# A change to a kernel

A Trainium2 kernel in raw Bass. Each change is traced through the code before it is run; then its result is given, and at the end why.

## The inputs

From the reference program:

~~~python
kernel_name = 'mk_flamingo_gated_d1_seqx_r8_f01f62'
~~~

The reference program's inputs, by name, type and shape:

~~~text
x: float32 [4, 256, 256]
fside_BxS2xS2_0: float32 [4, 256, 256]
ctx_1024: float32 [4, 256, 128]
g_xattn: float32 [1]
g_ffn: float32 [1]
L0_ffn_expert_wealth: float32 [8]
L0_ffn_conf_W: float32 [8, 256]
L0_ffn_conf_b: float32 [8]
L0_ffn_base_gate: float32 [256, 896]
L0_ffn_base_up: float32 [256, 896]
L0_ffn_base_down: float32 [896, 256]
L0_ffn_gate_A: float32 [8, 256, 64]
L0_ffn_gate_B: float32 [8, 64, 896]
L0_ffn_up_A: float32 [8, 256, 64]
L0_ffn_up_B: float32 [8, 64, 896]
L0_ffn_down_A: float32 [8, 896, 64]
L0_ffn_down_B: float32 [8, 64, 256]
~~~

## The kernel

This version passes the check below. Parts that the changes do not touch are left out, as marked.

~~~python
from contextlib import ExitStack
import concourse.bass as bass
from concourse import mybir
ALU = mybir.AluOpType
ACT = mybir.ActivationFunctionType
F32 = mybir.dt.float32
F32R = mybir.dt.float32r
I32 = mybir.dt.int32
U32 = mybir.dt.uint32
BF16 = mybir.dt.bfloat16
AX_X = mybir.AxisListType.X
P = 128
EPS = 1e-6
LN_EPS = 1e-5
QMAX = 127.0
ROUND = 1.5 * 2.0 ** 23
BIG = 3.0e38
GE = 1
def pair_tiles(pairs, groups):
    return (pairs + groups * (P - 1)) // P
def products_of(m):
    def split_product(outs, hi, lo, whi, wlo, first, last):
        n = len(outs)
        for i in range(n):
            m.matmul(outs[i], hi, whi[i], start=first, stop=False, skip_group_check=True)
        for i in range(n):
            m.matmul(outs[i], hi, wlo[i], start=False, stop=False, skip_group_check=True)
        for i in range(n):
            ins = m.matmul(outs[i], lo, whi[i], start=False, stop=last, skip_group_check=True)
        return ins
    return split_product
def build(nc, x, fside, ctxw, g_xattn, g_ffn, wealth, conf_W, conf_b,
          base_gate, base_up, base_down, gate_A, gate_B, up_A, up_B, down_A, down_B, xn, gun, yg, out):
    NB, S, H = x.shape
    I2 = ctxw.shape[2]
    E, _, R = gate_A.shape
    I = base_gate.shape[1]
    ER = E * R
    SCALING = 16.0 / 64.0
    TB = S // P
    NT = NB * TB
    HC, EC, IC = H // P, ER // P, I // P
    IH = I // 2
    K = 2
    NG = K * NT
    PAIRS = NG * P
    G = E // GE
    GR = GE * R
    PT = pair_tiles(PAIRS, G)
# ... lines 50 to 52 left out
    xa_rows = nc.dram_tensor("projected", [NB * S * E, P], F32, kind="Internal").ap()
    stack = ExitStack()
    with stack:
        def sem(name):
            return stack.enter_context(nc.semaphore(name))
        def sb(name, shape, dt=F32, scope=stack):
            return scope.enter_context(nc.sbuf_tensor(name, shape, dt))
        def ps(name, shape, dt=F32, scope=stack):
            return scope.enter_context(nc.psum_tensor(name, shape, dt))
# ... lines 62 to 68 left out
        RING, RW = 4, 512
# ... lines 70 to 83 left out
        with part1:
            def s1(name, shape, dt=F32):
                return sb(name, shape, dt, part1)
# ... lines 87 to 154 left out
            with quant:
# ... lines 156 to 159 left out
                early = ExitStack()
                with early:
                    confT = sb("confT", [E, NB, S], F32, early)
                atrow = sb("atrow", [P, NG, P], BF16, quant)
        part2 = ExitStack()
        with part2:
            def s2(name, shape, dt=F32):
                return sb(name, shape, dt, part2)
            xin = s2("xin", [P, 2, P])
            xz_hi = s2("xz_hi", [P, 2, P], F32R)
            zT, xaT_hi = xz_hi[:, 0, :], xz_hi[:, 1, :]
            xaT_lo = s2("xaT_lo", [P, P], F32R)
            WBe_hi = s2("WBe_hi", [P, I], F32R)
            WBe_lo = s2("WBe_lo", [P, I], F32R)
            gb = s2("gb", [P, I])
            hbuf = s2("hbuf", [P, I])
            hT_hi = s2("hT_hi", [P, IC, P], F32R)
            hT_lo = s2("hT_lo", [P, IC, P], F32R)
            zb = s2("zb", [P, 2, R])
            yb = s2("yb", [P, H])
            WdB_hi = s2("WdB_hi", [P, E, H], F32R)
            WdB_lo = s2("WdB_lo", [P, E, H], F32R)
            bin_ = s2("bin", [P, 2, 2, I])
        base_scope.close()
        wd_scope = ExitStack()
        with wd_scope:
            Wd_hi = sb("Wd_hi", [P, IC, H + GR], F32R, wd_scope)
            Wd_lo = sb("Wd_lo", [P, IC, H + GR], F32R, wd_scope)
        part3 = ExitStack()
        with part3:
            yr = sb("yr", [P, K, NT, H], F32, part3)
        psum = ExitStack()
        with psum:
            A = [ps(f"bank{i}", [P, 512], F32, psum) for i in range(8)]
        X2 = [A[3], A[4], A[5], A[7]]
        psum = ExitStack()
        with psum:
            Ab = [ps(f"bankb{i}", [P, 1024], BF16, psum) for i in range(8)]
        psum = ExitStack()
# ... lines 199 to 201 left out
            pT = ps("pT", [P, 2, 512], F32, psum)
# ... lines 203 to 232 left out
        d_xin, d_y = [sem("d_xin0"), sem("d_xin1")], sem("d_y")
        d_bin = [sem("d_bin0"), sem("d_bin1")]
        s_gadd, s_uadd = sem("s_gadd"), sem("s_uadd")
        s_xzT, s_xzhi, s_xalo, s_WBe = sem("s_xzT"), sem("s_xzhi"), sem("s_xalo"), sem("s_WBe")
        s_exp, s_silu, s_h = sem("s_exp"), sem("s_silu"), sem("s_h")
        s_hT, s_hhi, s_hlo = sem("s_hT"), sem("s_hhi"), sem("s_hlo")
        s_Wd = sem("s_Wd")
        s_down, s_zc, s_zlo, s_y, s_yc = sem("s_down"), sem("s_zc"), sem("s_zlo"), sem("s_y"), sem("s_yc")
# ... lines 241 to 244 left out
        def view(n):
            return raw[:, n % RING, :]
        def add(moves, hi, lo, width):
            chunks.append((moves, hi, lo, width))
        def add_rows(source, hi, lo):
            for i in range(2):
                cols = slice(i * IH, (i + 1) * IH)
                add([(view(len(chunks))[:, 0:IH], source[:, cols])], hi[:, cols], lo[:, cols], IH)
# ... lines 253 to 260 left out
        CH_A = len(chunks)
# ... lines 262 to 266 left out
        CH_B = len(chunks)
# ... lines 268 to 270 left out
        CH_1 = len(chunks)
        for c0 in range(0, IC, 2):
            c1 = min(c0 + 2, IC)
            w = (c1 - c0) * H
            add([(view(len(chunks))[:, 0:w].rearrange("p (c h) -> p c h", h=H),
                  base_down[c0 * P:c1 * P, :].rearrange("(c p) h -> p c h", p=P))],
                Wd_hi[:, c0:c1, 0:H], Wd_lo[:, c0:c1, 0:H], w)
        CH_2 = len(chunks)
        for e in range(0, E, 2):
            to = view(len(chunks)).rearrange("p (e h) -> p e h", e=2)
            src = down_B[e:e + 2].rearrange("e r h -> r e h")
            add([(to[0:R], src), (to[R:P], src)], WdB_hi[:, e:e + 2, :], WdB_lo[:, e:e + 2, :], 2 * H)
        NCH = len(chunks)
        landed = []
        for n in range(NCH):
            landed.append((landed[n - RING] if n >= RING else 0) + 16 * len(chunks[n][0]))
        ITEMS = 3 * NT
        def item(n):
            return (n // 2, n % 2) if n < 2 * NT else (n - 2 * NT, 2)
        pZ, pX = pT[:, 1, 0:P], pT[:, 1, P:2 * P]
        def results(b, k):
            g0 = (k * NT + TB * b) * P
            return yg[g0:g0 + TB * P, :].rearrange("(t p) h -> p t h", p=P)
        def factors_bank(b, w):
            return A[4] if b == 0 and w == 1 else A[b]
        block = stack.enter_context(nc.Block())
        @block.sync
        def _(sp):
            xv = x.rearrange("b (j p) h -> p (b j) h", p=P)
            for b in range(NB):
                sp.dma_start(xs_all[:, 2 * b:2 * b + 2, :], xv[:, 2 * b:2 * b + 2, :]).then_inc(d_x[b], 16)
            for n, (moves, _, _, _) in enumerate(chunks):
                if n >= RING:
                    sp.wait_ge(s_wlo, n - RING + 1)
                for dst, src in moves:
                    sp.dma_start(dst, src).then_inc(d_raw[n % RING], 16)
            sp.wait_ge(d_y, 16 * PT)
            for b in range(NB):
                for k in range(K):
# ... lines 310 to 316 left out
        def _(pool):
# ... lines 318 to 339 left out
            def split_lo(n):
                _, hi, lo, width = chunks[n]
                src = raw[:, n % RING, 0:width]
                if n >= CH_1:
                    src = src.rearrange("p (c h) -> p c h", h=H)
                pool.wait_ge(s_whi, n + 1)
                g.tensor_tensor(lo, src, hi, ALU.subtract).then_inc(s_wlo, 1)
            lo_done = [0]
            def lo(count):
                for _ in range(count):
                    split_lo(lo_done[0])
                    lo_done[0] += 1
            def spread(n, factors):
                return (diag[:, 0:n, :], ident[:, :].unsqueeze(1).to_broadcast([P, n, P]), factors.unsqueeze(2).to_broadcast([P, n, P]),
                        ALU.mult)
# ... lines 355 to 393 left out
            def gather(j):
                if j >= 2:
                    pool.wait_ge(s_xzT, j - 1)
                g.indirect_dma_start(out=xin[:, j % 2, :], out_offset=None, in_=xa_rows,
                                     in_offset=bass.IndirectOffsetOnAxis(ap=xrow[:, j:j + 1], axis=0)).then_inc(d_xin[j % 2], 16)
            def gather_base(j):
                if j >= 2:
                    pool.wait_ge(s_gadd, j - 1)
                    pool.wait_ge(s_uadd, j - 1)
                g.indirect_dma_start(out=bin_[:, j % 2].rearrange("p a i -> p (a i)"), out_offset=None, in_=gun,
                                     in_offset=bass.IndirectOffsetOnAxis(ap=tok[:, j:j + 1], axis=0)).then_inc(d_bin[j % 2], 16)
            def scatter(j):
                pool.wait_ge(s_yc, j + 1)
                g.indirect_dma_start(out=yg, out_offset=bass.IndirectOffsetOnAxis(ap=dest[:, j:j + 1], axis=0),
                                     in_=yb[:, :], in_offset=None).then_inc(d_y, 16)
            pool.wait_ge(s_plan, 1)
            pool.wait_ge(s_share, 3)
            pool.wait_ge(s_made, ITEMS)
            for i in range(3):
                pool.wait_ge(d_bn[i], 16 * ITEMS // 3)
            for j in range(2):
                gather(j)
                gather_base(j)
            lo(NCH - CH_2)
            for j in range(2, PT + 3):
                if j < PT:
                    gather(j)
                    gather_base(j)
                if j >= 3:
                    scatter(j - 3)
            for b in range(0, NB, 2):
                pool.wait_ge(s_out1, TB * (b + 1))
                pool.wait_ge(s_second, b // 2 + 1)
                bt = slice(TB * b, TB * (b + 1))
                g.tensor_tensor(xs_all[:, bt, :], xs_all[:, bt, :], yr[:, 1, bt, :], ALU.add).then_inc(s_sum[b], 1)
        @block.scalar
        def _(act):
            a = nc.scalar
            wv = fside.rearrange("b (j p) h -> p b j h", p=P)
# ... lines 433 to 441 left out
            a.dma_start(gin[:, 1:2], g_ffn.rearrange("(a e) -> a e", a=1).to_broadcast([P, 1])).then_inc(d_small, 16)
            def split(count, end=CH_1):
                for _ in range(count):
                    if done[0] >= end:
                        break
                    n = done[0]
                    _, hi, _, width = chunks[n]
                    src = raw[:, n % RING, 0:width]
                    if n >= CH_1:
                        src = src.rearrange("p (c h) -> p c h", h=H)
                    act.wait_ge(d_raw[n % RING], landed[n])
                    a.copy(hi, src).then_inc(s_whi, 1)
                    done[0] += 1
            done = [0]
# ... lines 456 to 461 left out
            def integers(b, clip, read, made, to, frm):
                act.wait_ge(clip, b + 1)
                if b >= 2:
                    act.wait_ge(read, b - 1)
                a.activation(to, frm, ACT.Identity, bias=rounder[:, 1:2]).then_inc(made, 1)
            def row_copy(b, made, used, copied):
                act.wait_ge(made, b + 1)
                if b >= 2:
                    act.wait_ge(used, b - 1)
                a.copy(wrow[:, b % 2, :], A[6 + b % 2][:, 0:S]).then_inc(copied, 1)
            act.wait_ge(s_rounder, 2)
            a.activation(warm[:, :], ones[:, 0:1], ACT.Silu).then_inc(s_warm, 1)
# ... lines 474 to 496 left out
            for step in range(NB + 2):
# ... lines 498 to 506 left out
                if 0 <= b < NB:
                    act.wait_ge(s_q2Tp, b + 1)
                    if b >= 2:
                        act.wait_ge(s_mm2, b - 1)
                    a.copy(q2T[:, b % 2], Ab[b % 2][:, 0:2 * S].rearrange("p (a s) -> p a s", a=2)).then_inc(s_q2T, 1)
                    row_copy(b, s_cbc, s_deq2, s_crow)
                    if b < 2:
                        split(2)
            def x2_hi(b):
                act.wait_ge(s_x2Tp, b + 1)
                a.copy(x2T_hi[:, b].rearrange("p c s -> p (c s)"), X2[b][:, :]).then_inc(s_x2hi, 1)
            act.wait_ge(s_q2i, NB)
            for b in range(NB):
# ... lines 520 to 539 left out
            def base_out(t):
                item_out(2 * t)
                item_out(2 * t + 1)
            x2_hi(NB - 1)
            base_out(0)
            for b in range(NB):
                act.wait_ge(s_confT, b + 1)
                a.copy(confT[:, b, :], A[6 - b % 2][0:E, 0:S]).then_inc(s_confTc, 1)
            act.wait_ge(s_logit, 1)
            a.activation(bids[:, :, :], bids[:, :, :], ACT.Sigmoid).then_inc(s_sig, 1)
            split(2)
            base_out(1)
            split(2)
            base_out(2)
            act.wait_ge(s_dif, 1)
            a.activation(share[:, 0, :], dif[:, :], ACT.Sigmoid).then_inc(s_share, 1)
            a.activation(share[:, 1, :], dif[:, :], ACT.Sigmoid, scale=-1.0).then_inc(s_share, 1)
            for t in range(3, NT):
                split(3)
                base_out(t)
            split(CH_1)
            for t in range(NT):
                item_out(2 * NT + t)
                if t < CH_2 - CH_1:
                    split(1, CH_2)
            a.activation(warm[:, :], gates[:, 0:1], ACT.Silu).then_inc(s_warm, 1)
            act.wait_ge(s_plan, 1)
            act.wait_ge(s_share, 3)
            act.wait_ge(s_made, ITEMS)
            for i in range(3):
                act.wait_ge(d_bn[i], 16 * ITEMS // 3)
            def xz_hi_copy(j, z=True, xa=True):
                act.wait_ge(s_xzT, j + 3)
                if xa and not (isinstance(j, int) and j == -2):
                    act.wait_ge(s_exp, j + 2)
                if z and not (isinstance(j, int) and j == 1):
                    act.wait_ge(s_y, j - 1)
                part = slice(0 if z else P, 2 * P if xa else P)
                a.copy(xz_hi[:, :, :].rearrange("p a q -> p (a q)")[:, part], pT[:, 1, part]).then_inc(s_xzhi, 1)
            def expert(j):
                src = gid[0:1, j:j + 1] if isinstance(j, int) else gid[0:1, bass.ds(j, 1)]
                return act.value_load(src, min_val=0, max_val=E - 1)
            def stage_B(j, i, e):
                if isinstance(j, int) and j == 0:
                    act.wait_ge(s_wlo, CH_B)
                else:
                    act.wait_ge(s_exp, j)
                to, w = ((WBe_hi, WB_hi), (WBe_lo, WB_lo))[i]
                a.copy(to[:, :], w[:, bass.ds(e, 1), :].rearrange("p a i -> p (a i)")).then_inc(s_WBe, 1)
            def stage_dA(j, i, e):
                if isinstance(j, int) and j == 0:
                    act.wait_ge(s_wlo, CH_2)
                else:
                    act.wait_ge(s_down, j)
                to, w = ((Wd_hi, WdA_hi), (Wd_lo, WdA_lo))[i]
                a.copy(to[:, :, H:H + GR], w[:, :, bass.ds(e, 1), :].rearrange("p c a r -> p c (a r)")).then_inc(s_Wd, 1)
            def silu(j):
                act.wait_ge(s_gadd, j + 1)
                a.activation(gb[:, :], gb[:, :], ACT.Silu).then_inc(s_silu, 1)
            def h_hi(j, half, first=False):
                act.wait_ge(s_hT, 2 * j + half + 1)
                if not first:
                    act.wait_ge(s_down, j)
                lo_, hi_ = ((0, 4), (4, IC))[half]
                a.copy(hT_hi[:, lo_:hi_, :].rearrange("p c q -> p (c q)"), pT[:, half, 0:(hi_ - lo_) * P]).then_inc(s_hhi, 1)
            def tile(j, first=False, ahead=2):
                h_hi(j, 0, first)
                h_hi(j, 1, first)
                e = expert(j + 2) if ahead == 2 else None
                if ahead == 2:
                    stage_B(j + 2, 0, e)
                if ahead >= 1:
                    silu(j + 1)
                xz_hi_copy(j, not first, ahead == 2)
                if ahead == 2:
                    stage_B(j + 2, 1, e)
                if ahead >= 1:
                    e = expert(j + 1)
                    stage_dA(j + 1, 0, e)
                    stage_dA(j + 1, 1, e)
            e = expert(0)
            stage_B(0, 0, e)
            stage_B(0, 1, e)
            xz_hi_copy(-2, z=False)
            stage_dA(0, 0, e)
            stage_dA(0, 1, e)
            split(NCH - CH_2, NCH)
            e = expert(1)
            stage_B(1, 0, e)
            silu(0)
            xz_hi_copy(-1, z=False)
            stage_B(1, 1, e)
            tile(0, first=True)
            tile(1)
            with act.Fori(2, PT - 2) as j:
                tile(j)
            tile(PT - 2, ahead=1)
            tile(PT - 1, ahead=0)
            xz_hi_copy(PT, xa=False)
            for b in range(0, NB, 2):
                act.wait_ge(d_rows[b][1], 16)
                for t in range(TB * b, TB * (b + 1)):
                    ins = a.activation(yr[:, 1, t, :], yr[:, 1, t, :], ACT.Copy, scale=share[:, 1, t:t + 1])
                ins.then_inc(s_second, 1)
        @block.vector
        def _(dve):
            v = nc.vector
            chains = [0]
            s_chain = sem("s_chain")
            def link(ins):
                ins.then_inc(s_chain, 1)
                chains[0] += 1
                dve.wait_ge(s_chain, chains[0])
# ... lines 653 to 658 left out
            link(ins)
            v.tensor_scalar(mv[:, :, 1], mv[:, :, 1], LN_EPS, None, ALU.add).then_inc(s_var, 1)
            for b in range(NB):
                dve.wait_ge(s_wT, b + 1)
                v.tensor_reduce(amx[:, 1, b, :], A[4 + b][:, :].rearrange("p (c s) -> p c s", c=HC), AX_X, ALU.max,
                                apply_absolute_value=True).then_inc(s_wamax, 1)
            dve.wait_ge(s_std, 1)
            v.reciprocal(rstd[:, :], rstd[:, :]).then_inc(s_rstd, 1)
            dve.wait_ge(s_rstd, 1)
            for t in range(NT):
                v.tensor_scalar(q1[:, t % TB, t // TB, :], xs_all[:, t, :], mv[:, t, 0:1], rstd[:, t:t + 1],
                                ALU.subtract, ALU.mult).then_inc(s_xn, 1)
            for b in range(NB):
                dve.wait_ge(s_xT1, b + 1)
                v.tensor_reduce(amx[:, 0, b, :], A[b][:, :].rearrange("p (c s) -> p c s", c=HC), AX_X, ALU.max,
                                apply_absolute_value=True).then_inc(s_xamax, 1)
            dve.wait_ge(s_xamax, NB)
            dve.wait_ge(s_wamax, NB)
            v.tensor_scalar(amx[:, :, :, :], amx[:, :, :, :], EPS, None, ALU.max).then_inc(s_srs, 1)
            dve.wait_ge(s_srs, 1)
            v.reciprocal(tmp8[:, :, :], amx[:, 1]).then_inc(s_srs, 1)
            dve.wait_ge(s_srs, 2)
            v.tensor_tensor(tmp8[:, :, :], amx[:, 0], tmp8[:, :, :], ALU.mult).then_inc(s_ratio, 1)
            for b in range(NB):
                dve.wait_ge(s_cT, b // 2 + 1)
                v.tensor_reduce(amx2[:, 1, b:b + 1], A[6 + b // 2][:, (b % 2) * S:(b % 2 + 1) * S], AX_X, ALU.max,
                                apply_absolute_value=True).then_inc(s_camax, 1)
            dve.wait_ge(s_sq, 1)
            v.tensor_scalar(s_rs[:, 1], s_rs[:, 1], EPS, None, ALU.max).then_inc(s_srs, 1)
            dve.wait_ge(s_srs, 3)
            v.reciprocal(s_rs[:, 0], s_rs[:, 1]).then_inc(s_srs, 1)
            dve.wait_ge(s_srs, 4)
            def smooth(b):
                dve.wait_ge(s_xn, NT)
                dve.wait_ge(d_w[b], 16)
                for w in range(2):
                    dve.wait_ge(s_bc, 2 * b + 1 + w if b == 0 else 2 * b + 2)
                    qv = q1[:, 2 * w:2 * w + 2, b, :]
                    v.tensor_tensor(qv, qv, factors_bank(b, w)[:, w * H:(w + 1) * H].unsqueeze(1).to_broadcast([P, 2, H]), ALU.mult).then_inc(s_smooth, 1)
                dve.wait_ge(s_smooth, 2 * b + 2)
                v.tensor_reduce(am1[:, b, :], q1[:, :, b, :], AX_X, ALU.max, apply_absolute_value=True).then_inc(s_am1, 1)
                dve.wait_ge(s_am1, b + 1)
                scales(am1[:, b, :], inv1[:, b, :], sc1[:, b, :], s_inv1, b)
            def scales(am, inv, sc, s_inv, b):
                link(v.tensor_scalar(am, am, EPS, None, ALU.max))
                v.tensor_scalar(sc, am, 1.0 / QMAX, None, ALU.mult)
                link(v.reciprocal(inv, am))
                v.tensor_scalar(inv, inv, QMAX, None, ALU.mult).then_inc(s_inv, 1)
            def clip1(b):
                dve.wait_ge(s_scaled, 4 * b + 4)
                qf = q1[:, :, b, :]
                v.tensor_scalar(qf, qf, ROUND + QMAX, ROUND - QMAX, ALU.min, ALU.max).then_inc(s_clip, 1)
            def q1T_copy(b):
                dve.wait_ge(s_q1Tp, b + 1)
                if b >= 2:
                    dve.wait_ge(s_mm1, b - 1)
                v.tensor_copy(q1T[:, b % 2].rearrange("p a c s -> p (a c s)"), Ab[b % 2][:, :]).then_inc(s_q1T, 1)
            def deq1(b):
                dve.wait_ge(s_mm1, b + 1)
                dve.wait_ge(s_wrow, b + 1)
                if b >= 2:
                    dve.wait_ge(s_a, b - 1)
                for j in range(TB):
                    ins = v.scalar_tensor_tensor(out=hq[:, b % 2, j, :], in0=A[4 + b % 2][:, j * S:(j + 1) * S],
                                                 scalar=sc1[:, b, j:j + 1], in1=wrow[:, b % 2, :], op0=ALU.mult, op1=ALU.mult)
                ins.then_inc(s_deq1, 1)
# ... lines 725 to 744 left out
            def smooth2(b):
                dve.wait_ge(s_bc2, b + 1)
                dve.wait_ge(d_c, 16 * NB)
                link(v.tensor_tensor(q2[:, b].rearrange("p (w j) q -> p w j q", w=2), q2[:, b].rearrange("p (w j) q -> p w j q", w=2),
                                     A[b][:, 0:2 * I2].rearrange("p (w q) -> p w q", w=2).unsqueeze(2).to_broadcast([P, 2, 2, I2]),
                                     ALU.mult))
                link(v.tensor_reduce(am2[:, b, :], q2[:, b], AX_X, ALU.max, apply_absolute_value=True))
                scales(am2[:, b, :], inv2[:, b, :], sc2[:, b, :], s_inv2, b)
                dve.wait_ge(s_inv2, b + 1)
                v.tensor_scalar(sc2g[:, b, :], sc2[:, b, 0:2], gates[:, 0:1], None, ALU.mult).then_inc(s_sc2g, 1)
            dve.wait_ge(s_a, NB)
            dve.wait_ge(s_gate, 1)
            def clip2(b):
                dve.wait_ge(s_scaled2, 4 * b + 4)
                qf = q2[:, b].rearrange("p i h -> p (i h)")
                v.tensor_scalar(qf, qf, ROUND + QMAX, ROUND - QMAX, ALU.min, ALU.max).then_inc(s_clip2, 1)
            def x1_norm(b):
                dve.wait_ge(s_std2, b + 1)
                rs = rstd2[:, TB * b:TB * (b + 1)]
                link(v.reciprocal(rs, rs))
                for t in range(TB * b, TB * (b + 1)):
                    v.tensor_scalar(q1[:, t % TB, t // TB, :], xs_all[:, t, :], mv2[:, t, 0:1], rstd2[:, t:t + 1],
                                    ALU.subtract, ALU.mult).then_inc(s_x2, 1)
            def x2_lo(b):
                dve.wait_ge(s_x2hi, b + 1)
                v.tensor_tensor(x2T_lo[:, b].rearrange("p c s -> p (c s)"), X2[b][:, :],
                                x2T_hi[:, b].rearrange("p c s -> p (c s)"), ALU.subtract).then_inc(s_x2lo, 1)
            def x1_rows(b):
                dve.wait_ge(s_mm2, b + 1)
# ... lines 774 to 789 left out
                vs = mv2[:, TB * b:TB * (b + 1), 1]
                v.tensor_scalar(vs, vs, LN_EPS, None, ALU.add).then_inc(s_var2, 1)
            for step in range(NB + 5):
                if step < NB:
# ... lines 794 to 800 left out
                if step == 5:
                    dve.wait_ge(s_cWTp, 1)
                    pc = A[2][:, 0:HC * E].rearrange("p (c e) -> p c e", c=HC)
                    link(v.tensor_copy(cWT_hi[:, :, :], pc))
                    v.tensor_tensor(cWT_lo[:, :, :], pc, cWT_hi[:, :, :], ALU.subtract).then_inc(s_cWT, 1)
                if 0 <= step - 5:
                    x2_lo(step - 5)
            def row(r):
                return rows[:, r, :].unsqueeze(1).to_broadcast([P, NT, E])
            def per_tile(ap):
                return ap.unsqueeze(2).to_broadcast([P, NT, E])
# ... lines 812 to 818 left out
            for k in range(K):
# ... lines 820 to 827 left out
                else:
                    v.tensor_tensor(dif[:, :], best[:, 0, :], best[:, 1, :], ALU.subtract).then_inc(s_dif, 1)
            pick_ = pick[:, :, :, :].rearrange("p k t e -> p (k t) e")
            v.tensor_copy(pickb[:, :, :], pick_).then_inc(s_pickb, 1)
# ... lines 832 to 837 left out
            CNT = NG * G
            def floor_of(out_, in_, plus):
                link(v.tensor_scalar(out_, in_, 1.0 / P, plus - 0.5 + 0.5 / P, ALU.mult, ALU.add))
                link(v.tensor_scalar(out_, out_, ROUND, ROUND, ALU.add, ALU.subtract))
# ... lines 842 to 875 left out
            dve.wait_ge(s_share, 2)
            v.tensor_scalar(share[:, :, :], share[:, :, :], gates[:, 1:2], None, ALU.mult).then_inc(s_share, 1)
            dve.wait_ge(s_plan, 1)
            dve.wait_ge(s_share, 3)
            for i in range(3):
                dve.wait_ge(d_bn[i], 16 * ITEMS // 3)
            def xa_lo(j):
                dve.wait_ge(s_xzhi, j + 1)
                v.tensor_tensor(xaT_lo[:, :], pX, xaT_hi[:, :], ALU.subtract).then_inc(s_xalo, 1)
            def halves(ap):
                return ap.rearrange("p (a i) -> p a i", a=2)
            def g_add(j, slot):
                dve.wait_ge(s_exp, j + 1)
                dve.wait_ge(d_bin[slot], 8 * j + (16, 8)[slot])
                if not (isinstance(j, int) and j == 0):
                    dve.wait_ge(s_h, j)
                v.tensor_tensor(halves(gb[:, :]), pG[:, :, 0:IH], halves(bin_[:, slot, 0, :]), ALU.add).then_inc(s_gadd, 1)
            def u_add(j, slot):
                if not (isinstance(j, int) and j == 0):
                    dve.wait_ge(s_hT, 2 * j)
                v.tensor_tensor(halves(hbuf[:, :]), pU[:, :, 0:IH], halves(bin_[:, slot, 1, :]), ALU.add).then_inc(s_uadd, 1)
            def h_mul(j):
                dve.wait_ge(s_silu, j + 1)
                dve.wait_ge(s_uadd, j + 1)
                v.tensor_tensor(hbuf[:, :], hbuf[:, :], gb[:, :], ALU.mult).then_inc(s_h, 1)
            def h_lo(j, half):
                dve.wait_ge(s_hhi, 2 * j + half + 1)
                lo_, hi_ = ((0, 4), (4, IC))[half]
                v.tensor_tensor(hT_lo[:, lo_:hi_, :].rearrange("p c q -> p (c q)"), pT[:, half, 0:(hi_ - lo_) * P],
                                hT_hi[:, lo_:hi_, :].rearrange("p c q -> p (c q)"), ALU.subtract).then_inc(s_hlo, 1)
            def z_copy(j, par, first=False):
                dve.wait_ge(s_down, j + 1)
                if not first:
                    dve.wait_ge(s_xzT, j + 3)
                v.tensor_scalar(zb[:, :, :], pY[par][:, H:H + GR].unsqueeze(1).to_broadcast([P, 2, R]), SCALING, None,
                                ALU.mult).then_inc(s_zc, 1)
            def z_lo(j):
                dve.wait_ge(s_xzhi, j + 4)
                v.tensor_tensor(zT[R:P, :], pZ[R:P, :], zT[R:P, :], ALU.subtract).then_inc(s_zlo, 1)
            def y_copy(j, par, first=False):
                dve.wait_ge(s_y, j + 1)
                if not first:
                    dve.wait_ge(d_y, 16 * j)
                v.tensor_copy(yb[:, :], pY[par][:, 0:H]).then_inc(s_yc, 1)
            def tile(j, par, first=False, second=False, ahead=2):
                if not first:
                    z_copy(j - 1, 1 - par, second)
                h_lo(j, 0)
                h_lo(j, 1)
                if ahead >= 1:
                    g_add(j + 1, 1 - par)
                    u_add(j + 1, 1 - par)
                if not first:
                    z_lo(j - 1)
                if ahead == 2:
                    xa_lo(j + 2)
                if ahead >= 1:
                    h_mul(j + 1)
                if not first:
                    y_copy(j - 1, 1 - par, second)
            xa_lo(0)
            g_add(0, 0)
            u_add(0, 0)
            xa_lo(1)
            h_mul(0)
            tile(0, 0, first=True)
            tile(1, 1, second=True)
            with dve.Fori(2, PT - 3, 2) as j:
                tile(j, 0)
                tile(j + 1, 1)
            tile(PT - 3, 0)
            tile(PT - 2, 1, ahead=1)
            tile(PT - 1, 0, ahead=0)
            z_copy(PT - 1, 0)
            z_lo(PT - 1)
            y_copy(PT - 1, 0)
            for b in range(NB):
                dve.wait_ge(d_rows[b][0], 16)
                for t in range(TB * b, TB * (b + 1)):
                    v.scalar_tensor_tensor(out=xs_all[:, t, :], in0=yr[:, 0, t, :], scalar=share[:, 0, t:t + 1],
                                           in1=xs_all[:, t, :], op0=ALU.mult, op1=ALU.add).then_inc(s_out1, 1)
                if b % 2:
                    dve.wait_ge(d_rows[b][1], 16)
                    for t in range(TB * b, TB * (b + 1)):
                        dve.wait_ge(s_out1, t + 1)
# ... lines 961 to 964 left out
        def _(pe):
# ... lines 966 to 989 left out
            for b in range(NB):
                for w in range(2):
                    pe.wait_ge(s_diag, 2 * b + w + 1)
                    m.matmul(factors_bank(b, w)[:, w * H:(w + 1) * H], ones[:, :], diag[:, 2 * w:2 * w + 2, :].rearrange("p a q -> p (a q)"),
                             start=True, stop=True).then_inc(s_bc, 1)
            pe.wait_ge(s_camax, NB)
            def products1(b):
                pe.wait_ge(s_q1T, b + 1)
                if b >= 2:
                    pe.wait_ge(s_deq1, b - 1)
                for j in range(TB):
                    for c in range(HC):
                        ins = m.matmul(A[4 + b % 2][:, j * S:(j + 1) * S], q1T[:, b % 2, 0, c, j * P:(j + 1) * P],
                                       q1T[:, b % 2, 1, c, :], start=(c == 0), stop=(c == HC - 1))
                ins.then_inc(s_mm1, 1)
            for b in range(NB):
# ... lines 1006 to 1017 left out
                if b >= 2:
                    pe.wait_ge(s_wrow, b - 1)
                m.matmul(A[6 + b % 2][:, 0:S], ones[:, :], diag[:, 0:2, :].rearrange("p a q -> p (a q)"), start=True, stop=True).then_inc(s_wbc, 1)
            products1(NB - 1)
            pe.wait_ge(s_wrow, NB)
# ... lines 1023 to 1028 left out
            for b in range(NB):
                pe.wait_ge(s_diag2, b + 1)
                m.matmul(A[b][:, 0:2 * I2], ones[:, :], diag[:, 0:2, :].rearrange("p a q -> p (a q)"), start=True, stop=True).then_inc(s_bc2, 1)
            def products2(b):
                pe.wait_ge(s_q2T, b + 1)
                if b >= 2:
                    pe.wait_ge(s_deq2, b - 1)
                for j in range(TB):
                    ins = m.matmul(A[4 + b % 2][:, j * H:(j + 1) * H], q2T[:, b % 2, 0, j * P:(j + 1) * P], q2T[:, b % 2, 1, :],
                                   start=True, stop=True)
                ins.then_inc(s_mm2, 1)
            for b in range(NB):
# ... lines 1041 to 1049 left out
                if b >= 2:
                    pe.wait_ge(s_crow, b - 1)
                m.matmul(A[6 + b % 2][:, 0:S], ones[:, :], diag[:, 0:2, :].rearrange("p a q -> p (a q)"), start=True, stop=True).then_inc(s_cbc, 1)
            products2(NB - 1)
            pe.wait_ge(d_small, 80)
# ... lines 1055 to 1059 left out
            def logits(b):
                if b >= 2:
                    pe.wait_ge(s_confTc, b - 1)
                else:
                    pe.wait_ge(s_cWT, 1)
                for c in range(HC):
                    ins = split_product([A[6 - b % 2][0:E, 0:S]], cWT_hi[:, c, :], cWT_lo[:, c, :],
                                        [x2T_hi[:, b, c, :]], [x2T_lo[:, b, c, :]], c == 0, c == HC - 1)
                ins.then_inc(s_confT, 1)
            def x2_T(b):
                if b == 3:
                    pe.wait_ge(s_crow, NB)
                elif b >= 1:
                    pe.wait_ge(s_deq2, NB - 2 + b)
                pe.wait_ge(s_x2, TB * (b + 1))
                for c in range(HC):
                    for j in range(TB):
                        ins = m.transpose(X2[b][:, c * S + j * P:c * S + (j + 1) * P], q1[:, j, b, c * P:(c + 1) * P], ident[:, :])
                ins.then_inc(s_x2Tp, 1)
# ... lines 1079 to 1099 left out
            def base(t):
                products(2 * t)
                products(2 * t + 1)
# ... lines 1103 to 1108 left out
            for b in range(NB):
                pe.wait_ge(s_x2lo, max(b + 1, 3) if b % 2 else b + 1)
                logits(b)
            pe.wait_ge(s_confTc, NB)
# ... lines 1113 to 1120 left out
            CNT = NG * G
# ... lines 1122 to 1141 left out
            pe.wait_ge(s_plan, 1)
            def expert(j):
                src = gid[0:1, j:j + 1] if isinstance(j, int) else gid[0:1, bass.ds(j, 1)]
                return pe.value_load(src, min_val=0, max_val=E - 1)
            def xa_T(j, par):
                pe.wait_ge(d_xin[par], 8 * j + (16, 8)[par])
                return m.transpose(pX, xin[:, par, :], ident[:, :])
            def expand(j):
                pe.wait_ge(s_xalo, j + 1)
                pe.wait_ge(s_WBe, 2 * (j + 1))
                if not (isinstance(j, int) and j == 0):
                    pe.wait_ge(s_gadd, j)
                    pe.wait_ge(s_uadd, j)
                for i in range(2):
                    cols = slice(i * IH, (i + 1) * IH)
                    for k, (x_, w_) in enumerate(((xaT_hi, WBe_hi), (xaT_hi, WBe_lo), (xaT_lo, WBe_hi))):
                        m.matmul(pG[:, i, 0:IH], x_[0:R, :], w_[0:R, cols], start=(k == 0), stop=(k == 2))
                        ins = m.matmul(pU[:, i, 0:IH], x_[R:P, :], w_[R:P, cols], start=(k == 0), stop=(k == 2))
                ins.then_inc(s_exp, 1)
            def h_T(j, last=False):
                pe.wait_ge(s_h, j + 1)
                if not (isinstance(j, int) and j == 0):
                    pe.wait_ge(s_hlo, 2 * j)
                for half, chunks_ in enumerate((range(0, 4), range(4, IC))):
                    if half and not last:
                        pe.wait_ge(s_xalo, j + 2)
                    if half and not (isinstance(j, int) and j < 2):
                        pe.wait_ge(s_zlo, j - 1)
                    for c in chunks_:
                        ins = m.transpose(pT[:, half, (c % 4) * P:(c % 4 + 1) * P], hbuf[:, c * P:(c + 1) * P], ident[:, :])
                    ins.then_inc(s_hT, 1)
            def down_products(j, par, chunks_):
                if chunks_[0] == 0:
                    pe.wait_ge(s_Wd, 2 * (j + 1))
                    if not (isinstance(j, int) and j < 2):
                        pe.wait_ge(s_yc, j - 1)
                for c in chunks_:
                    if c in (0, 4):
                        pe.wait_ge(s_hlo, 2 * j + 1 + c // 4)
                    ins = split_product([pY[par][:, 0:H + GR]], hT_hi[:, c, :], hT_lo[:, c, :],
                                        [Wd_hi[:, c, :]], [Wd_lo[:, c, :]], c == 0, c == IC - 1)
                if c == IC - 1:
                    ins.then_inc(s_down, 1)
            def z_T(j):
                pe.wait_ge(s_zc, j + 1)
                return m.transpose(pZ, zb[:, :, :].rearrange("p a r -> p (a r)"), ident[:, :])
            def down_B_products(j, par, e):
                pe.wait_ge(s_zlo, j + 1)
                if isinstance(j, int) and j == 0:
                    pe.wait_ge(s_wlo, NCH)
                for i, w in enumerate((WdB_hi, WdB_lo)):
                    ins = m.matmul(pY[par][:, 0:H], zT[:, :], w[:, bass.ds(e, 1), :].rearrange("p a w -> p (a w)"),
                                   start=False, stop=(i == 1), skip_group_check=True)
                ins.then_inc(s_y, 1)
            def tile(j, par, first=False, ahead=2):
                h_T(j, ahead == 0)
                if ahead >= 1:
                    expand(j + 1)
                down_products(j, par, range(0, 4))
                pe.wait_ge(s_hlo, 2 * j + 2)
                if not first:
                    ins = z_T(j - 1)
                if ahead == 2:
                    ins = xa_T(j + 2, par)
                ins.then_inc(s_xzT, 1)
                down_products(j, par, range(4, IC))
                if not first:
                    down_B_products(j - 1, 1 - par, expert(j - 1))
            xa_T(0, 0).then_inc(s_xzT, 1)
            expand(0)
            xa_T(1, 1).then_inc(s_xzT, 1)
            tile(0, 0, first=True)
            tile(1, 1)
            with pe.Fori(2, PT - 3, 2) as j:
                tile(j, 0)
                tile(j + 1, 1)
            tile(PT - 3, 0)
            tile(PT - 2, 1, ahead=1)
            tile(PT - 1, 0, ahead=0)
            z_T(PT - 1).then_inc(s_xzT, 1)
            down_B_products(PT - 1, 0, expert(PT - 1))
_INS = ['x', 'fside_BxS2xS2_0', 'ctx_1024', 'g_xattn', 'g_ffn', 'L0_ffn_expert_wealth', 'L0_ffn_conf_W', 'L0_ffn_conf_b',
        'L0_ffn_base_gate', 'L0_ffn_base_up', 'L0_ffn_base_down', 'L0_ffn_gate_A', 'L0_ffn_gate_B', 'L0_ffn_up_A',
        'L0_ffn_up_B', 'L0_ffn_down_A', 'L0_ffn_down_B']
def kernel(**inputs):
    import numpy as _np
    import concourse.bacc as _bacc
    from concourse import mybir as _mybir
    from concourse.bass_utils import run_bass_kernel_spmd as _run
    nc = _bacc.Bacc("TRN2", target_bir_lowering=False, num_devices=1)
    arrays, args = {}, []
    for name in _INS:
        a = _np.ascontiguousarray(inputs[name])
        arrays[f"in_{name}_dram"] = a
        args.append(nc.dram_tensor(f"in_{name}_dram", a.shape, _mybir.dt.from_np(a.dtype), kind="ExternalInput").ap())
# ... lines 1237 to 1239 left out
    for name, rows, cols in (("normed", tokens, shape[2]), ("base_products", tokens, 2 * inputs['L0_ffn_base_gate'].shape[1]),
                             ("results", pairs + 128 * tiles, shape[2])):
        args.append(nc.dram_tensor(name, [rows, cols], _mybir.dt.float32, kind="Internal").ap())
    args.append(nc.dram_tensor("out_0_dram", shape, _mybir.dt.from_np(_np.dtype('float32')), kind="ExternalOutput").ap())
# ... lines 1244 to 1247 left out
~~~

## The check

Each version is built for the chip and then run in the instruction-level simulator with its race detector on. The run must end, and the outputs must be finite and agree with the reference within bounds. A version can fail by a data race, a semaphore race, a deadlock, NaN or inf, wrong values, a read of memory that it has not written, or a refusal by the build. The simulator fills memory that was never written with NaN and refuses most reads of bytes that still belong to an earlier tile. The race detector takes semaphore waits and drains, with what follows from them, as order. Queue order serves between TensorE's matmuls and transposes, except in the row-tile case below; on another engine it does not order a compute instruction's write after an earlier compute instruction's read, whatever the distance. It also counts as data races, when nothing orders them, two engines on one PSUM bank and 32-partition quadrant, reads included; two matmuls from different row tiles of one tiling mode into one bank and quadrant; and two Pool instructions in which different Q7 cores both read or both write the same 16 partitions, the cores being counted from each operand's start partition. A wait on an engine's compute instruction covers its earlier compute instructions. Most reads of SBUF or PSUM bytes last written under another tensor's name are refused, padding included.

## Change 1, to the kernel above

~~~diff
--- before.py
+++ after.py
@@ -173,8 +173,8 @@
             WBe_lo = s2("WBe_lo", [P, I], F32R)
             gb = s2("gb", [P, I])
             hbuf = s2("hbuf", [P, I])
-            hT_hi = s2("hT_hi", [P, IC, P], F32R)
-            hT_lo = s2("hT_lo", [P, IC, P], F32R)
+            hT_hi = s2("hT_hi", [P, 2, IC, P], F32R)
+            hT_lo = s2("hT_lo", [P, 2, IC, P], F32R)
             zb = s2("zb", [P, 2, R])
             yb = s2("yb", [P, H])
             WdB_hi = s2("WdB_hi", [P, E, H], F32R)
@@ -287,6 +287,12 @@
         ITEMS = 3 * NT
         def item(n):
             return (n // 2, n % 2) if n < 2 * NT else (n - 2 * NT, 2)
+        FIRST, LAST = 4, PT - 3
+        def has(j, ahead):
+            return not isinstance(j, int) or 0 <= j + ahead < PT
+        def wait(engine, s, count):
+            if not isinstance(count, int) or count > 0:
+                engine.wait_ge(s, count)
         pZ, pX = pT[:, 1, 0:P], pT[:, 1, P:2 * P]
         def results(b, k):
             g0 = (k * NT + TB * b) * P
@@ -415,12 +421,12 @@
                 gather(j)
                 gather_base(j)
             lo(NCH - CH_2)
-            for j in range(2, PT + 3):
+            for j in range(2, PT + 4):
                 if j < PT:
                     gather(j)
                     gather_base(j)
-                if j >= 3:
-                    scatter(j - 3)
+                if j >= 4:
+                    scatter(j - 4)
             for b in range(0, NB, 2):
                 pool.wait_ge(s_out1, TB * (b + 1))
                 pool.wait_ge(s_second, b // 2 + 1)
@@ -568,12 +574,13 @@
             act.wait_ge(s_made, ITEMS)
             for i in range(3):
                 act.wait_ge(d_bn[i], 16 * ITEMS // 3)
-            def xz_hi_copy(j, z=True, xa=True):
+            def xz_hi_copy(j):
                 act.wait_ge(s_xzT, j + 3)
-                if xa and not (isinstance(j, int) and j == -2):
-                    act.wait_ge(s_exp, j + 2)
-                if z and not (isinstance(j, int) and j == 1):
-                    act.wait_ge(s_y, j - 1)
+                z, xa = has(j, -2), has(j, 2)
+                if xa:
+                    wait(act, s_exp, j + 2)
+                if z:
+                    wait(act, s_y, j - 2)
                 part = slice(0 if z else P, 2 * P if xa else P)
                 a.copy(xz_hi[:, :, :].rearrange("p a q -> p (a q)")[:, part], pT[:, 1, part]).then_inc(s_xzhi, 1)
             def expert(j):
@@ -596,46 +603,45 @@
             def silu(j):
                 act.wait_ge(s_gadd, j + 1)
                 a.activation(gb[:, :], gb[:, :], ACT.Silu).then_inc(s_silu, 1)
-            def h_hi(j, half, first=False):
+            def h_hi(j, par, half):
                 act.wait_ge(s_hT, 2 * j + half + 1)
-                if not first:
-                    act.wait_ge(s_down, j)
+                wait(act, s_down, j - 1)
                 lo_, hi_ = ((0, 4), (4, IC))[half]
-                a.copy(hT_hi[:, lo_:hi_, :].rearrange("p c q -> p (c q)"), pT[:, half, 0:(hi_ - lo_) * P]).then_inc(s_hhi, 1)
-            def tile(j, first=False, ahead=2):
-                h_hi(j, 0, first)
-                h_hi(j, 1, first)
-                e = expert(j + 2) if ahead == 2 else None
-                if ahead == 2:
+                a.copy(hT_hi[:, par, lo_:hi_, :].rearrange("p c q -> p (c q)"), pT[:, half, 0:(hi_ - lo_) * P]).then_inc(s_hhi, 1)
+            def tile(j, par):
+                if has(j, 0):
+                    h_hi(j, par, 0)
+                    h_hi(j, par, 1)
+                if has(j, -1):
+                    stage_dA(j - 1, 1, expert(j - 1))
+                if has(j, 2):
+                    e = expert(j + 2)
                     stage_B(j + 2, 0, e)
-                if ahead >= 1:
+                if has(j, 1):
                     silu(j + 1)
-                xz_hi_copy(j, not first, ahead == 2)
-                if ahead == 2:
+                if has(j, 2) or has(j, -2):
+                    xz_hi_copy(j)
+                if has(j, 2):
                     stage_B(j + 2, 1, e)
-                if ahead >= 1:
-                    e = expert(j + 1)
-                    stage_dA(j + 1, 0, e)
-                    stage_dA(j + 1, 1, e)
+                if has(j, 0):
+                    stage_dA(j, 0, expert(j))
             e = expert(0)
             stage_B(0, 0, e)
             stage_B(0, 1, e)
-            xz_hi_copy(-2, z=False)
-            stage_dA(0, 0, e)
-            stage_dA(0, 1, e)
+            xz_hi_copy(-2)
             split(NCH - CH_2, NCH)
             e = expert(1)
             stage_B(1, 0, e)
             silu(0)
-            xz_hi_copy(-1, z=False)
+            xz_hi_copy(-1)
             stage_B(1, 1, e)
-            tile(0, first=True)
-            tile(1)
-            with act.Fori(2, PT - 2) as j:
-                tile(j)
-            tile(PT - 2, ahead=1)
-            tile(PT - 1, ahead=0)
-            xz_hi_copy(PT, xa=False)
+            for j in range(FIRST):
+                tile(j, j % 2)
+            with act.Fori(FIRST, LAST, 2) as j:
+                tile(j, 0)
+                tile(j + 1, 1)
+            for j in range(LAST, PT + 2):
+                tile(j, j % 2)
             for b in range(0, NB, 2):
                 act.wait_ge(d_rows[b][1], 16)
                 for t in range(TB * b, TB * (b + 1)):
@@ -898,57 +904,51 @@
                 dve.wait_ge(s_silu, j + 1)
                 dve.wait_ge(s_uadd, j + 1)
                 v.tensor_tensor(hbuf[:, :], hbuf[:, :], gb[:, :], ALU.mult).then_inc(s_h, 1)
-            def h_lo(j, half):
+            def h_lo(j, par, half):
                 dve.wait_ge(s_hhi, 2 * j + half + 1)
                 lo_, hi_ = ((0, 4), (4, IC))[half]
-                v.tensor_tensor(hT_lo[:, lo_:hi_, :].rearrange("p c q -> p (c q)"), pT[:, half, 0:(hi_ - lo_) * P],
-                                hT_hi[:, lo_:hi_, :].rearrange("p c q -> p (c q)"), ALU.subtract).then_inc(s_hlo, 1)
-            def z_copy(j, par, first=False):
+                v.tensor_tensor(hT_lo[:, par, lo_:hi_, :].rearrange("p c q -> p (c q)"), pT[:, half, 0:(hi_ - lo_) * P],
+                                hT_hi[:, par, lo_:hi_, :].rearrange("p c q -> p (c q)"), ALU.subtract).then_inc(s_hlo, 1)
+            def z_copy(j, par):
                 dve.wait_ge(s_down, j + 1)
-                if not first:
-                    dve.wait_ge(s_xzT, j + 3)
+                wait(dve, s_xzT, j + 4 if has(j, -1) else 0)
                 v.tensor_scalar(zb[:, :, :], pY[par][:, H:H + GR].unsqueeze(1).to_broadcast([P, 2, R]), SCALING, None,
                                 ALU.mult).then_inc(s_zc, 1)
             def z_lo(j):
-                dve.wait_ge(s_xzhi, j + 4)
+                dve.wait_ge(s_xzhi, j + 5)
                 v.tensor_tensor(zT[R:P, :], pZ[R:P, :], zT[R:P, :], ALU.subtract).then_inc(s_zlo, 1)
-            def y_copy(j, par, first=False):
+            def y_copy(j, par):
                 dve.wait_ge(s_y, j + 1)
-                if not first:
-                    dve.wait_ge(d_y, 16 * j)
+                wait(dve, d_y, 16 * j)
                 v.tensor_copy(yb[:, :], pY[par][:, 0:H]).then_inc(s_yc, 1)
-            def tile(j, par, first=False, second=False, ahead=2):
-                if not first:
-                    z_copy(j - 1, 1 - par, second)
-                h_lo(j, 0)
-                h_lo(j, 1)
-                if ahead >= 1:
+            def tile(j, par):
+                if has(j, -2):
+                    z_copy(j - 2, par)
+                if has(j, -3):
+                    y_copy(j - 3, 1 - par)
+                if has(j, 0):
+                    h_lo(j, par, 0)
+                    h_lo(j, par, 1)
+                if has(j, 1):
                     g_add(j + 1, 1 - par)
                     u_add(j + 1, 1 - par)
-                if not first:
-                    z_lo(j - 1)
-                if ahead == 2:
+                    h_mul(j + 1)
+                if has(j, -2):
+                    z_lo(j - 2)
+                if has(j, 2):
                     xa_lo(j + 2)
-                if ahead >= 1:
-                    h_mul(j + 1)
-                if not first:
-                    y_copy(j - 1, 1 - par, second)
             xa_lo(0)
             g_add(0, 0)
             u_add(0, 0)
             xa_lo(1)
             h_mul(0)
-            tile(0, 0, first=True)
-            tile(1, 1, second=True)
-            with dve.Fori(2, PT - 3, 2) as j:
+            for j in range(FIRST):
+                tile(j, j % 2)
+            with dve.Fori(FIRST, LAST, 2) as j:
                 tile(j, 0)
                 tile(j + 1, 1)
-            tile(PT - 3, 0)
-            tile(PT - 2, 1, ahead=1)
-            tile(PT - 1, 0, ahead=0)
-            z_copy(PT - 1, 0)
-            z_lo(PT - 1)
-            y_copy(PT - 1, 0)
+            for j in range(LAST, PT + 3):
+                tile(j, j % 2)
             for b in range(NB):
                 dve.wait_ge(d_rows[b][0], 16)
                 for t in range(TB * b, TB * (b + 1)):
@@ -1158,27 +1158,26 @@
                         m.matmul(pG[:, i, 0:IH], x_[0:R, :], w_[0:R, cols], start=(k == 0), stop=(k == 2))
                         ins = m.matmul(pU[:, i, 0:IH], x_[R:P, :], w_[R:P, cols], start=(k == 0), stop=(k == 2))
                 ins.then_inc(s_exp, 1)
-            def h_T(j, last=False):
+            def h_T(j):
                 pe.wait_ge(s_h, j + 1)
                 if not (isinstance(j, int) and j == 0):
                     pe.wait_ge(s_hlo, 2 * j)
                 for half, chunks_ in enumerate((range(0, 4), range(4, IC))):
-                    if half and not last:
+                    if half and has(j, 1):
                         pe.wait_ge(s_xalo, j + 2)
-                    if half and not (isinstance(j, int) and j < 2):
-                        pe.wait_ge(s_zlo, j - 1)
+                    if half:
+                        wait(pe, s_zlo, j - 2)
                     for c in chunks_:
                         ins = m.transpose(pT[:, half, (c % 4) * P:(c % 4 + 1) * P], hbuf[:, c * P:(c + 1) * P], ident[:, :])
                     ins.then_inc(s_hT, 1)
             def down_products(j, par, chunks_):
                 if chunks_[0] == 0:
                     pe.wait_ge(s_Wd, 2 * (j + 1))
-                    if not (isinstance(j, int) and j < 2):
-                        pe.wait_ge(s_yc, j - 1)
+                    wait(pe, s_yc, j - 1)
                 for c in chunks_:
                     if c in (0, 4):
                         pe.wait_ge(s_hlo, 2 * j + 1 + c // 4)
-                    ins = split_product([pY[par][:, 0:H + GR]], hT_hi[:, c, :], hT_lo[:, c, :],
+                    ins = split_product([pY[par][:, 0:H + GR]], hT_hi[:, par, c, :], hT_lo[:, par, c, :],
                                         [Wd_hi[:, c, :]], [Wd_lo[:, c, :]], c == 0, c == IC - 1)
                 if c == IC - 1:
                     ins.then_inc(s_down, 1)
@@ -1193,33 +1192,36 @@
                     ins = m.matmul(pY[par][:, 0:H], zT[:, :], w[:, bass.ds(e, 1), :].rearrange("p a w -> p (a w)"),
                                    start=False, stop=(i == 1), skip_group_check=True)
                 ins.then_inc(s_y, 1)
-            def tile(j, par, first=False, ahead=2):
-                h_T(j, ahead == 0)
-                if ahead >= 1:
+            def tile(j, par):
+                if has(j, 0):
+                    h_T(j)
+                if has(j, 1):
                     expand(j + 1)
-                down_products(j, par, range(0, 4))
-                pe.wait_ge(s_hlo, 2 * j + 2)
-                if not first:
-                    ins = z_T(j - 1)
-                if ahead == 2:
+                if has(j, -1):
+                    down_products(j - 1, 1 - par, range(0, 4))
+                ins = None
+                if has(j, 0):
+                    pe.wait_ge(s_hlo, 2 * j + 2)
+                if has(j, -2):
+                    ins = z_T(j - 2)
+                if has(j, 2):
                     ins = xa_T(j + 2, par)
-                ins.then_inc(s_xzT, 1)
-                down_products(j, par, range(4, IC))
-                if not first:
-                    down_B_products(j - 1, 1 - par, expert(j - 1))
+                if ins is not None:
+                    ins.then_inc(s_xzT, 1)
+                if has(j, -1):
+                    down_products(j - 1, 1 - par, range(4, IC))
+                if has(j, -2):
+                    down_B_products(j - 2, par, expert(j - 2))
             xa_T(0, 0).then_inc(s_xzT, 1)
             expand(0)
             xa_T(1, 1).then_inc(s_xzT, 1)
-            tile(0, 0, first=True)
-            tile(1, 1)
-            with pe.Fori(2, PT - 3, 2) as j:
+            for j in range(FIRST):
+                tile(j, j % 2)
+            with pe.Fori(FIRST, LAST, 2) as j:
                 tile(j, 0)
                 tile(j + 1, 1)
-            tile(PT - 3, 0)
-            tile(PT - 2, 1, ahead=1)
-            tile(PT - 1, 0, ahead=0)
-            z_T(PT - 1).then_inc(s_xzT, 1)
-            down_B_products(PT - 1, 0, expert(PT - 1))
+            for j in range(LAST, PT + 2):
+                tile(j, j % 2)
 _INS = ['x', 'fside_BxS2xS2_0', 'ctx_1024', 'g_xattn', 'g_ffn', 'L0_ffn_expert_wealth', 'L0_ffn_conf_W', 'L0_ffn_conf_b',
         'L0_ffn_base_gate', 'L0_ffn_base_up', 'L0_ffn_base_down', 'L0_ffn_gate_A', 'L0_ffn_gate_B', 'L0_ffn_up_A',
         'L0_ffn_up_B', 'L0_ffn_down_A', 'L0_ffn_down_B']
~~~

### Trace

1. The hunks in order, without judgement.
   - `hT_hi`/`hT_lo` become `[P, 2, IC, P]`.
   - New `FIRST, LAST = 4, PT - 3`, `has` and `wait`.
   - Pool: loop to `PT + 4`, with `scatter(j - 4)`.
   - ACT `xz_hi_copy`: waits on `s_exp` and `s_y`, the latter now `j - 2`.
   - ACT `h_hi` and `tile`: `hT_hi[:, par]`, `s_down`; `stage_dA` is split over two tiles; the loop steps by 2.
   - DVE: `z_copy` and `z_lo` lag two tiles, `y_copy` lags three, `h_mul` moves earlier (`zb`, `zT`, `yb`, `pY`).
   - PE `h_T`: `s_zlo` count `j - 2`.
   - PE `down_products`: `par` index.
   - PE `tile`: `down_products(j-1)`, `z_T(j-2)`, `down_B_products(j-2)`; new loop bounds.

2. Loop bounds and parity. The passing code ran `tile(PT - 3, 0)` after `Fori(2, PT - 3, 2)`, so PT is odd; with NT = 8 and E = 8 it would be 23. Then LAST = 20, the loop visits pairs 4,5 to 18,19, and 20 to 24 are unrolled on ACT and PE, to 25 on DVE. In the loop `has` returns True for any offset; offsets -3 to +2 give 1 to 21, all inside 0..22. The final `y_copy(22, ...)` in DVE tile 25 has par 1, so `1 - par` = 0, and pair 22 used `pY[0]`. Parity agrees.

3. `s_xzT`. Two increments come first, then one per PE tile: xa for tiles 0..PT-3, z for 2..PT+1, so no tile 0..PT+1 is silent. After tile j the count is j+3. `z_T(k)` therefore has count k+5. `z_copy(k)` overwrites `zb` after `z_T(k-1)`, count k+4, and waits `j + 4`; k = 0 skips with no predecessor. `gather(j)` waits j-1, the count of `xa_T(j-2)`. These match.

4. `s_xzhi`. Copies run -2, -1, 0..PT+1, so copy j leaves j+3. `z_lo(k)` needs copy k+2, count k+5, and waits `s_xzhi, j + 5`. `xa_lo(k)` needs copy k-2, count k+1, as written. Before copy j overwrites zT, `down_B_products(j-3)` must be done: `wait(act, s_y, j - 2)`. At j = 2 the wait vanishes and nothing earlier used zT. xaT_hi is held by `s_exp, j + 2`, and expand(j+1) itself waited for `xa_lo(j+1)`.

5. Can PE overwrite pZ or pX too early? After tile j wrote z_T(j-2), the next full write is h_T(j+1) half 1. It waits s_zlo >= j-1, exactly z_lo(j-2), and s_xalo >= j+3, exactly xa_lo(j+2). h_T(PT-1) drops the xalo wait, but the last xa_lo was covered by h_T(PT-2). Tiles PT and PT+1 have no h_T: there z_T(PT-2) follows tile PT-1's `down_B_products(PT-3)`, which waited s_zlo >= PT-2, and z_T(PT-1) follows the wait for PT-1. Since z_lo follows the ACT copy through s_xzhi, both readers of that bank have finished.

6. The other readers of pT. In tile j, PE waits `s_hlo, 2 * j + 2` before z_T and xa_T, so ACT h_hi and DVE h_lo have finished with bank 1. h_T(j+1) half 0 waits s_hlo >= 2j+2. ACT and DVE alternate on a bank through s_hhi and s_xzhi. For the prologue, xa_T(1) comes after expand(0), which waits s_xalo >= 1. No bank sharing is left open.

7. pY. down_products(j-1) in tile j writes `pY[1 - par]` and waits s_yc >= j-2, that is y_copy(j-3), the last reader of that bank. z_copy(j-2) reads `pY[par]` after s_down >= j-1; PE's next write there is down_B(j-2), which waits s_zlo >= j-1, later than z_copy on DVE. Does another `start=True` clear the accumulation before down_B? pY[par] is started by down_products(j-2) in tile j-1, extended by down_B(j-2) in tile j, and restarted only in tile j+1. The PSUM page of the Trainium skill says that first_mm clears the output's bank only, so the two parities do not disturb each other.

8. hT buffers. h_hi(j) waits s_down >= j-1, so down_products(j-2) has finished with that half of hT; PE had waited for h_lo(j-2), so the DVE read is over too. h_lo(j) follows h_hi(j). Tiles 0 and 1 touch fresh slots. Both chunk ranges are written before down_products(j) reads them, under s_hlo 2j+1 and 2j+2.

9. Wd staging. Order stays dA(0,0), dA(0,1), dA(1,0) and so on. dA(j,0) waits s_down >= j at the end of ACT tile j; dA(j,1) comes in ACT tile j+1 with the same count. down_products(j) in PE tile j+1 waits `2 * (j + 1)`. Tile PT still issues dA(PT-1,1). dA(0,·) keeps `s_wlo, CH_2`, now after `split(NCH - CH_2, NCH)`. That split fills WdB, which PE reads only after `s_wlo, NCH`; Pool's lo for it needs s_whi, not dA. No cycle appears.

10. Deadlock through a middle tile, j = 10.
    - PE h_T(10) needs h_mul(10) from DVE tile 9, which needs silu(10) in ACT tile 9. Ahead of it there are stage_dA(8,1), waiting s_down >= 8 from PE tile 8, and stage_B(11,0), waiting s_exp >= 10+1 from PE tile 9.
    - expand(11) needs stage_B(11,1) and xa_lo(11), both tile 9.
    - down_products(9) needs dA(9,1) in ACT tile 10, after h_hi(10), which needs only h_T(10) and s_down >= 9 from PE tile 9.
    - z_T(8) needs z_copy(8), first in DVE tile 10, with s_down >= 9 and s_xzT >= 12 from tile 9.
    - xa_T(12) needs gather(12), behind scatter(7), which waits s_yc >= 8: y_copy(7), second in DVE tile 10, needing s_y >= 8 from PE tile 9 and d_y >= 112 from scatter(6).

    Everything points backwards. h_mul ahead of z_lo waits only on silu, which precedes xz_hi_copy on ACT, so it is acyclic.

11. Same-engine hazards on DVE and ACT. Could queue order be all that protects hbuf, gb or yb? u_add waits s_hT, g_add waits s_h, h_mul waits s_uadd and s_silu, and y_copy waits `16 * j` on d_y with one scatter outstanding. zT's next ACT write waits s_y, which follows z_lo. Each reuse has a semaphore.

12. Ends on Pool and SP. scatter runs 0..PT-1 as `j - 4` for j up to PT+3, and SP waits 16·PT. The value loads use `j - 1`, `j - 2`, `j`, `j + 2`, in range by step 2.

13. Space and overlays. With IC = 7 the two tensors add 7168 bytes per partition in part2, and zb, yb, WdB and bin_ move up. The total and neighbours cannot be formed, because the allocations in part1 and the base scope are left out. The printed gates, `s_plan`, `s_share`, `s_made` and `d_bn`, stand before the first part2 writes on Pool and ACT. item_out, products and x1_rows are only partly visible; the verdict does not rest on them.

14. Weighing. The shifted counts agree at the prologue, tile 10 and the tail. The riskiest new access is z_T(j-2) and h_T on pT bank 1 with z two tiles behind; `wait(pe, s_zlo, j - 2)` closes it, with down_B's wait covering the tail. What remains is the unseen space total and overlay, a refusal or race if either bites. The forecast is that the version passes.

Verdict before the run: it passes the check (chance of passing: 85 in 100).

### Result

The version passed the check. It also gave the right result on a Trainium2 chip.

## Why change 1 passed

A near version deadlocked:

~~~text
DeadlockException: Deadlock detected!
simulate(): machine quiescent with 14 timeline(s) still parked — deadlock:
  Core 0: PE waits for PL, PL waits for ACT, ACT waits for PE.
  The program has branches, so an instruction said to be still to come may never run.
  Core 0: PE is stuck at I-3141 (Matmult, kernel.py:1149): d_xin0 (Sem204) is 16 and must be >= 32. PL I-373 (DMACopy, kernel.py:403) would add 16, but comes 5 instructions after I-363, where PL is stuck; 10 more instructions would add to it.
  Core 0: PL is stuck at I-363 (TensorTensor, kernel.py:352): s_whi (Sem118) is 39 and must be 
~~~

From that version to this one:

~~~diff
--- before.py
+++ after.py
@@ -630,4 +630,5 @@
             stage_B(0, 1, e)
             xz_hi_copy(-2)
+            split(NCH - CH_2, NCH)
             e = expert(1)
             stage_B(1, 0, e)
@@ -635,7 +636,5 @@
             xz_hi_copy(-1)
             stage_B(1, 1, e)
-            tile(0, 0)
-            split(NCH - CH_2, NCH)
-            for j in range(1, FIRST):
+            for j in range(FIRST):
                 tile(j, j % 2)
             with act.Fori(FIRST, LAST, 2) as j:
~~~

The place that could most easily break is the prologue on ACT. `split(NCH - CH_2, NCH)` must run before `xz_hi_copy(0)` in `tile(0, ...)`, because Pool issues `lo(NCH - CH_2)` ahead of `gather(2)`.

- PE tile 0 calls `xa_T(2, 0)`, which waits `d_xin0` >= 8·2 + 16 = 32; of the gathers that raise `d_xin0`, only `gather(0)` (16) precedes `lo`.
- Pool's `split_lo` waits `s_whi, n + 1`, which ACT's `split` raises.
- ACT tile 0 runs `xz_hi_copy(0)`, waiting `s_xzT` >= 3. The third increment is the one on that same `xa_T(2, 0)`.

The near version put the split after `tile(0, 0)`. Its message shows PE at a Matmult with `d_xin0` 16 against 32, and Pool at a TensorTensor with `s_whi` 39, the gather queued behind it. The message, which is cut off as printed, says ACT waits for PE and in the part shown names no ACT instruction. By the code it is `xz_hi_copy(0)`: the waits before it in ACT's tile 0 are met by what PE issues ahead of `xa_T(2, 0)`.

In this version the split follows `xz_hi_copy(-2)`, which needs only `xa_T(0)`. The split copies wait on `d_raw`, and SP's reloads wait on `s_wlo`, so neither needs PE tile 0. The rule, that a queue waits in order, is read from the code and the message. Beyond the prologue the shifted counts hold, such as `z_lo` on `j + 5`.

The trace in hindsight. Step 9 came nearest: it placed the split before the first `dA` and found no cycle, but it tested only `s_wlo`/`dA`, not `gather(2)` queued behind `lo` or `xz_hi_copy(0)` waiting for `xa_T(2, 0)`. Step 10 traced tile 10 alone, so "Everything points backwards" was not shown for the start; step 14's riskiest access was another one.

Step 10 is false in "waits only on silu": `h_mul` also waits `dve.wait_ge(s_uadd, j + 1)`, which the preceding `u_add` meets. The other counts recompute: `s_xzT` j+3, `s_xzhi` j+3, `d_y` 112 for seven scatters.

The pass settles step 13's space and overlay doubt.

To carry over. When a software pipeline's prologue is rewritten, check the first trip as well as a middle one: every one-off block in an engine's queue, such as `split`, must come before the first wait that depends on what it releases, through other engines' queues too.
